# A change to a kernel

A Trainium2 kernel in raw Bass. Each change is traced through the code before it is run; then its result is given, and at the end why.

## The inputs

The reference program's inputs, by name, type and shape:

~~~text
x: float32 [8, 1024, 512]
cond_1024: float32 [8, 512]
L0_cond_base_layer: float32 [512, 512]
L0_cond_w1: float32 [512, 512]
L0_cond_b1: float32 [512]
L0_cond_w2: float32 [512, 8192]
L0_cond_b2: float32 [8192]
L0_cond_ln_g: float32 [512]
L0_cond_ln_b: float32 [512]
L1_cond_weight: float32 [512, 512]
~~~

## The kernel

This version passes the check below. Parts that the changes do not touch are left out, as marked.

~~~python
from contextlib import ExitStack
import concourse.bass as bass
from concourse import mybir
ALU = mybir.AluOpType
ACT = mybir.ActivationFunctionType
F32 = mybir.dt.float32
F32R = mybir.dt.float32r
P = 128
B = 8
T = 1024
D = 512
RANK = 8
KC = D // P
HALVES = 2
TH = T // HALVES
UNITS = 16
STORED = 5
BANKS = 4
RTMP = 2
LN_EPS = 1e-5
D_EPS = 1e-8
YS_SCALE = float(D) ** -0.5
STREAMS = 7
PAIRS = 4
RAW = 6
X_RING = 4
Q_RING = 8
FAST = (1, 2, 3, 4, 5, 6, 7)
STEPS = (("a11", "b11", 0, True), ("a12", "b21", 2, True), ("s2", "t2", 0, False), ("s3", "t3", 2, True),
         ("s1", "t1", 0, False), ("s4", "b22", 0, False), ("a22", "t4", 2, False))
X_QUARTER = {"b11": (0, 0), "b21": (0, 1), "b12": (1, 0), "b22": (1, 1)}
X_LAST = {(0, 0): "t1", (0, 1): "t4", (1, 0): "t3", (1, 1): "b22", "sum": "t2"}
X_HOME = {"b11": (0, 0), "b21": (0, 1), "b22": (1, 1), "t1": (0, 0), "t3": (1, 0), "t4": (0, 1), "t2": "sum"}
T4_SUMMED = (3, 4)
X_LOADS = (((1, 0), (0, 0), (0, 1), (1, 1)), ((0, 0), (0, 1), (1, 0), (1, 1)))
Q_HOME = {"a11": (0, 0), "a12": (0, 1), "a22": (1, 1), "s2": (0, 0), "s3": (1, 0), "s4": (0, 1), "s1": "sum"}
ORDER = (1, 3, 0, 5, 6, 7)
NO = {b: i for i, b in enumerate(ORDER)}
FIRST = 3
PAIR = (2, 4)
PAIR_SLOT = {"b11": 0, "b21": 1, "t2": 2, "t3": 3, "t1": 4, "b22": 0, "t4": 1}
PAIR_T = ("b11", "b21", "t2", "t1", "t3", "b22", "t4")
PAIR_S = ("s1", "s3", "s2", "s4")
LATE_AT = {(1, 4): (5, 0), (1, 5): (5, 1), (1, 6): (5, 2), (2, 0): (5, 3),
           (3, 4): (6, 0), (3, 5): (6, 1), (3, 6): (6, 2), (4, 0): (6, 3),
           (4, 5): (7, 0), (4, 6): (7, 1), (5, 5): (7, 2), (6, 0): (7, 3)}
RIGHT_IN = {2: 6, 4: 7}
RANK_AT = {(1, 0): (3, 0), (1, 1): (3, 1), (1, 2): (3, 2), (1, 3): (3, 3),
           (2, 1): (4, 0), (2, 2): (4, 1), (2, 3): (4, 2), (2, 4): (4, 3)}
BANK_ORDER = (0, 1, 2, 3, 5, 4, 6, 7)
W2_AFTER = {(1, 2): 7, ("pair", 1): 5, ("pair", 4): 4}
W2_HOME = (0, 1, 2, 3, 4, 5, 6, 0, 1, 2, 3, 4, 0, 1, 2, 3)
def cond_residual_kernel(nc, xT, condp, w0T, w0n, w1n, wm, w2u, b2q, out):
    ctx = ExitStack()
    with ctx:
        def sb(name, shape, dt=F32):
            return ctx.enter_context(nc.sbuf_tensor(name, shape, dt))
        def sem(name):
            return ctx.enter_context(nc.semaphore(name))
# ... lines 60 to 79 left out
        dts = sb("dts", [P, B, KC])
        dts_neg = sb("dts_neg", [P, B, KC])
# ... lines 82 to 90 left out
        d_row = nc.dram_tensor("d_row", (P, KC), F32).ap()
# ... lines 92 to 100 left out
        def pair_t(x):
            at = PAIR_SLOT[x]
            return xs[:, at] if at < X_RING else qs[:, 6:8]
        def w0_quarter(i, j):
            return w0raw[:, 2 * j:2 * j + 2, 2 * P * i:2 * P * i + 2 * P]
        s_raw = {"s1": s1_raw, "s3": w0_quarter(1, 0), "s2": w0_quarter(0, 0), "s4": w0_quarter(0, 1)}
        def w1_part(i, j, k):
            return w1s[:, 2 * i + k, 2 * P * j:2 * P * j + 2 * P]
        def pair_block(o, j):
            return base[:, PAIR[0] - 1:PAIR[1]:PAIR[1] - PAIR[0], o, 2 * P * j:2 * P * j + 2 * P]
        pairs = stream[:, 0:2].rearrange("p s (q o) n -> p (s q) o n", q=2)
# ... lines 112 to 114 left out
        tiles = [ctx.enter_context(nc.psum_tensor(f"tile{i}", [P, D], F32)) for i in range(BANKS)]
        acc2 = ctx.enter_context(nc.psum_tensor("acc2", [P, D], F32))
        spare = ctx.enter_context(nc.psum_tensor("spare", [P, D], F32))
        aux = [ctx.enter_context(nc.psum_tensor(f"aux{i}", [P, D], F32)) for i in range(2)]
# ... lines 119 to 127 left out
        stored = [sem(f"stored{i}") for i in range(PAIRS)]
# ... lines 129 to 161 left out
        tile_done = sem("tile_done")
        bank_free = sem("bank_free")
# ... lines 164 to 166 left out
        late_kept = sem("late_kept")
        ab_ready = sem("ab_ready")
        a_hi = sem("a_hi")
        a_lo = sem("a_lo")
        amk_ready = sem("amk_ready")
        bt_done = sem("bt_done")
        cols_ready = sem("cols_ready")
        c_done = sem("c_done")
        c_halved = sem("c_halved")
        c_step = sem("c_step")
        c_hi = sem("c_hi")
        c_lo = sem("c_lo")
        ac_done = sem("ac_done")
        p_summed = sem("p_summed")
        p_hi = sem("p_hi")
        p_lo = sem("p_lo")
        x_hi = sem("x_hi")
        x_lo = sem("x_lo")
        x_stepped = sem("x_stepped")
        t3_added = sem("t3_added")
        t1_added = sem("t1_added")
        t4_added = sem("t4_added")
        t4_summed = sem("t4_summed")
        dts_turned = sem("dts_turned")
        q_stepped = sem("q_stepped")
        block_out = sem("block_out")
        s_stepped = sem("s_stepped")
        s_hi = sem("s_hi")
        s_lo = sem("s_lo")
        t_scaled = sem("t_scaled")
        t_eyed = sem("t_eyed")
        t_stepped = sem("t_stepped")
        t_hi = sem("t_hi")
        t_lo = sem("t_lo")
        pair_done = sem("pair_done")
        pair_copied = sem("pair_copied")
        pair_added = sem("pair_added")
        EARLY = FIRST * KC
        x_op, q_op, tile_no, act_no, dve_no, x_used, q_used = {}, {}, {}, {}, {}, [], []
        raw_at, raw_loads, raw_after, loads, had, comes_free = {}, {}, {}, [0] * RAW, [None] * RAW, list(range(RAW))
        n_tile, n_act, n_dve = EARLY, EARLY - KC, 0
        for b in range(B):
            if b in FAST:
                for j, (q, x, _, _) in enumerate(STEPS):
                    x_op[b, x], q_op[b, q] = len(x_used), len(q_used)
                    x_used.append(n_tile + 2 * j + 2)
                    q_used.append(n_tile + 2 * j + 2)
                    for m in range(2):
                        tile_no[b, j, m] = n_tile + 2 * j + m + 1
                n_tile += 2 * len(STEPS)
                for i, name in enumerate(("a", "b", "c", "c12")):
# ... lines 218 to 249 left out
        def x_raw(b, home):
            return raw[raw_at[b, home]]
        def raw_loaded(engine, b, home):
            engine.wait_ge(x_loaded[raw_at[b, home]], 16 * raw_loads[b, home])
        def x_slot(b, x):
            return xs[:, x_op[b, x] % X_RING]
        def q_slot(b, q):
            return qs[:, q_op[b, q] % Q_RING]
        def q_raw(b, home):
            if home == "sum":
                return q_sum[:]
            i, j = home
            return base[:, (b - 1) % STORED, 2 * j:2 * j + 2, 2 * P * i:2 * P * i + 2 * P]
        def slot_of(b, name):
            return {"a": 0, "c11": 0, "b": 2 - b % 2, "c21": 2 - b % 2, "c": 1 + b % 2, "c22": 1 + b % 2, "c12": 3}[name]
        def late_fast(b):
            return KC * len([f for f in FAST if STORED <= f <= b])
        def keep(b, cc):
            return (b - 1) * KC + cc + 1
        def in_banks(b, cc):
            return (BANK_ORDER.index(b) - 1) * KC + cc + 1
        def rs_free(engine, b, kc):
            if b == 0:
                return
            if b > FIRST:
                engine.wait_ge(r_used, 3 * b)
            elif kc < KC - 1:
                engine.wait_ge(r_used, 3 * (b - 1) + kc + 1)
            else:
                engine.wait_ge(tile_done, b * KC)
        block = ctx.enter_context(nc.Block())
        @block.sync
        def _(sp):
            def load_w2(unit):
                at = W2_HOME[unit]
                if at in W2_HOME[:unit]:
                    sp.wait_ge(acc2_steps, max(u for u in range(unit) if W2_HOME[u] == at) + 1)
                elif at == 5:
                    sp.wait_ge(h_turned, 1)
                elif at == 6:
                    sp.wait_ge(h_done, 1)
                sp.dma_start(streams[at], w2u[unit]).then_inc(w2_loaded[at], 16)
            def load_x(b, h, cp):
                at = raw_at[b, (h, cp)]
                if raw_after[b, (h, cp)]:
                    sp.wait_ge(x_lo, raw_after[b, (h, cp)])
                else:
                    sp.wait_ge(acc2_steps, UNITS)
                sp.dma_start(raw[at], xT[b, h, cp]).then_inc(x_loaded[at], 16)
            sp.dma_start(cond_prm[:], condp).then_inc(cond_loaded, 16)
            sp.dma_start(w1s[:, 0], w1n[:, 0]).then_inc(w1_loaded[0], 16)
            sp.dma_start(w1s[:, 1], w1n[:, 1]).then_inc(w1_loaded[1], 16)
            sp.dma_start(w0raw[:, 1], w0T[:, 1]).then_inc(w0_loaded[1], 16)
            for kc in range(2, KC):
                sp.dma_start(w1s[:, kc], w1n[:, kc]).then_inc(w1_loaded[kc], 16)
            for kc in range(2, KC):
                sp.dma_start(w0raw[:, kc], w0T[:, kc]).then_inc(w0_loaded[kc], 16)
            sp.dma_start(wms, wm).then_inc(wm_loaded, 16)
            for unit in range(UNITS):
                load_w2(unit)
            sp.wait_ge(mask_ready, 1)
            sp.dma_start(b2s, b2q).then_inc(b2_loaded, 16)
            sp.wait_ge(t_lo, len(PAIR_T))
            sp.dma_start(w0nat, w0n).then_inc(w0n_loaded, 16)
            def store_block(b, name):
                slot = slot_of(b, name)
                h, oh = int(name[2]) - 1, int(name[1]) - 1
                sp.wait_ge(block_out, dve_no[b, name, 1])
                sp.dma_start(out[b, h, oh], pairs[:, slot]).then_inc(stored[slot], 16)
            for b in range(B):
                quarters = X_LOADS[b not in FAST]
                load_x(b, *quarters[0])
                load_x(b, *quarters[1])
                if b - 2 in FAST:
                    store_block(b - 2, "c21")
                if b - 1 in FAST:
                    store_block(b - 1, "c11")
                load_x(b, *quarters[2])
                load_x(b, *quarters[3])
                if b - 1 in FAST:
                    store_block(b - 1, "c22")
            if B - 2 in FAST:
                store_block(B - 2, "c21")
            if B - 1 in FAST:
                store_block(B - 1, "c11")
                store_block(B - 1, "c22")
                for m in range(2):
                    sp.wait_ge(block_out, dve_no[B - 1, "c21", m])
                    sp.dma_start(out[B - 1, 0, 1, :, m:m + 1],
                                 pairs[:, slot_of(B - 1, "c21"), m:m + 1]).then_inc(stored[slot_of(B - 1, "c21")], 16)
            for i in range(PAIRS):
                sp.wait_ge(stored[i], 16 * (B + (i == (slot_of(B - 1, "c21") if B - 1 in FAST else PAIRS - 1))))
        @block.gpsimd
        def _(pool):
            nc.gpsimd.memset(ones[:], 1.0).then_inc(pool_step, 1)
            nc.gpsimd.memset(base[:, 1, 2, 0:2 * P], 0.0).then_inc(pool_step, 1)
            nc.gpsimd.memset(sel3, 0.0).then_inc(pool_step, 1)
            nc.gpsimd.memset(eye4[:], 0.0).then_inc(pool_step, 1)
            pool.wait_ge(pool_step, 4)
            nc.gpsimd.affine_select(out=ident[:], in_=ones[:], compare_op=ALU.is_equal, fill=0.0, base=0,
                                    pattern=[[-1, P]], channel_multiplier=1).then_inc(consts_ready, 1)
            nc.gpsimd.affine_select(out=sel3, in_=sel3, compare_op=ALU.not_equal, fill=1.0, base=0,
                                    pattern=[[-4, 32], [-1, 4]], channel_multiplier=1).then_inc(consts_ready, 1)
            nc.gpsimd.affine_select(out=eye4[:], in_=eye4[:], compare_op=ALU.not_equal, fill=1.0, base=0,
                                    pattern=[[-1, 4], [1, 4]], channel_multiplier=0).then_inc(consts_ready, 1)
            pool.wait_ge(consts_ready, 3)
            for c in range(2):
                for g in range(2):
                    for q in range(2):
                        src = ident[:, q * 64:(q + 1) * 64].rearrange("p (r b) -> p r b", b=B)[:, :, 4 * g:4 * g + 4]
                        dst = perm[:, 2 * c + g].rearrange("p (u v r b) -> p u v r b", u=2, v=2, b=4)
                        for i in range(2):
                            at = dst[:, q, i] if c else dst[:, i, q]
                            nc.gpsimd.tensor_copy(at, src).then_inc(perm_ready, 1)
            def add_t3(b):
                raw_loaded(pool, b, (1, 0))
                nc.gpsimd.dma_start(x_raw(b, (1, 0)), xT[b, 1, 1], accum_op=ALU.add).then_inc(t3_added, 16)
            def add_t1(b):
                pool.wait_ge(x_lo, x_op[b, "b11"] + 1)
                pool.wait_ge(x_stepped, FAST.index(b) + 1)
                nc.gpsimd.dma_start(x_raw(b, (0, 0)), xT[b, 1, 0], accum_op=ALU.add).then_inc(t1_added, 16)
            def add_t4(b):
                pool.wait_ge(x_lo, x_op[b, "b21"] + 1)
                pool.wait_ge(x_stepped, FAST.index(b) + 1)
                nc.gpsimd.dma_start(x_raw(b, (0, 1)), x_raw(b, "sum"), accum_op=ALU.add).then_inc(t4_added, 16)
            def masked(b):
                if b < 4:
# ... lines 377 to 380 left out
                if at == 2:
                    pool.wait_ge(tile_done, EARLY)
                elif at > 2:
                    pool.wait_ge(ac_done, in_banks(BANK_ORDER[at - 2], KC - 1))
                nc.gpsimd.tensor_scalar(amk[:, at % 2], asq[:, b // 4].bitcast(F32), mask[:, 0, b % 4:b % 4 + 1], None,
                                        ALU.mult).then_inc(amk_ready, 1)
            pool.wait_ge(mask_ready, 1)
            masked(0)
            masked(1)
            masked(2)
            add_t3(1)
            masked(3)
            add_t1(1)
            add_t4(1)
            masked(5)
            add_t3(2)
            add_t1(2)
            add_t4(2)
            masked(4)
            add_t3(3)
            masked(6)
            add_t1(3)
            add_t3(4)
            masked(7)
            add_t1(4)
            add_t3(5)
            add_t1(5)
            add_t4(5)
            add_t3(6)
            add_t1(6)
            add_t4(6)
            add_t3(7)
            add_t1(7)
            add_t4(7)
        @block.scalar
        def _(act):
            nc.scalar.dma_start(w0raw[:, 0], w0T[:, 0]).then_inc(w0_loaded[0], 16)
            act.wait_ge(pool_step, 1)
            nc.scalar.activation(lns[:, 15, 0:1], ones[:, 0:1], ACT.Sqrt)
            def w0_high(kc):
                act.wait_ge(w0_eyed, kc + 1)
                nc.scalar.copy(w0s[:, 0, kc], w0raw[:, kc]).then_inc(w0_hi, 1)
            def r_high(b, kc):
                act.wait_ge(r_eyed, b * KC + kc + 1)
                rs_free(act, b, kc)
                nc.scalar.copy(rs[:, kc, 0], rtmp[:, kc % RTMP]).then_inc(r_hi, 1)
            def evacuate_base(b, chunks=range(KC)):
                for cc in chunks:
                    act.wait_ge(tile_done, b * KC + cc + 1)
                    nc.scalar.copy(base[:, ORDER[b] - 1, cc, :], tiles[cc][:]).then_inc(bank_free, 1)
            def w1_square(kc):
                act.wait_ge(w1_loaded[kc], 16)
                nc.scalar.activation(w1sq[:, kc], w1s[:, kc], ACT.Square).then_inc(w1sq_ready, 1)
            w0_high(0)
            r_high(0, 0)
            w1_square(0)
            act.wait_ge(ln_step, 5)
            nc.scalar.activation(lns[:, 12, 0:B], lns[:, 2, 0:B], ACT.Sqrt).then_inc(ln_root, 1)
# ... lines 439 to 447 left out
            act.wait_ge(d2_done, 1)
            nc.scalar.copy(d2_rows, aux[1][:, 0:P]).then_inc(d2_copied, 1)
            act.wait_ge(d_step, 1)
            nc.scalar.activation(lns[:, 4], lns[:, 3], ACT.Sqrt).then_inc(d_root, 1)
            nc.scalar.activation(lns[:, 15, 0:1], ones[:, 0:1], ACT.Gelu)
            act.wait_ge(h_done, 1)
            nc.scalar.copy(h_rows, aux[1][:, P:2 * P]).then_inc(h_copied, 1)
            act.wait_ge(d_step, 6)
            nc.scalar.dma_start(d_row, dinv[:, ORDER[0]]).then_inc(d_gathered, 16)
# ... lines 457 to 468 left out
            def pair_scale(x, i, j):
                for k in range(2):
                    for g, batch in enumerate(PAIR):
                        nc.scalar.activation(pair_raw[x][:, k, 2 * P * g:2 * P * g + 2 * P], w1_part(i, j, k), ACT.Copy,
                                             scale=ys[:, batch, 2 * i + k:2 * i + k + 1]).then_inc(t_scaled, 1)
            def t_high(x):
                nc.scalar.copy(pair_t(x)[:, 0], pair_raw[x]).then_inc(t_hi, 1)
            def pair_evacuate(name, j, oh, h):
                for m in range(2):
                    act.wait_ge(pair_done, 2 * j + m + 1)
                    nc.scalar.copy(pair_block(2 * oh + m, h),
                                   tiles[m][:].rearrange("p (g n) -> p g n", g=2)).then_inc(pair_copied, 1)
            act.wait_ge(r_lo, 2 * KC)
            pair_scale("b11", 0, 0)
# ... lines 483 to 527 left out
            def squared_rows(to, g, bank, n):
                act.wait_ge(perm_done, n)
                nc.scalar.copy(to[:, g], bank[:]).then_inc(squared, 1)
            def q_high(b, q):
                if b == 0:
                    act.wait_ge(tile_done, EARLY - KC + q + 1)
                    src = tiles[q][:]
                elif b in FAST:
                    if Q_HOME[q] == "sum" or q[0] == "s":
                        act.wait_ge(q_stepped, 4 * FAST.index(b) + {"s1": 1, "s3": 2, "s2": 3, "s4": 4}[q])
                    elif b < STORED:
                        act.wait_ge(p_summed, keep(b, KC - 1))
                    else:
                        act.wait_ge(late_kept, late_fast(b) - (2 if q == "a11" else 0))
                    src = q_raw(b, Q_HOME[q])
                else:
                    act.wait_ge(p_summed, keep(b, q))
                    src = base[:, b - 1, q, :]
                if q_op[b, q] >= Q_RING:
                    act.wait_ge(tile_done, q_used[q_op[b, q] - Q_RING])
                to = q_slot(b, q)[:, 0]
                if b in FAST:
                    to = to.rearrange("p (k n) -> p k n", k=2)
                nc.scalar.copy(to, src).then_inc(p_hi, 1)
            def r_scaled_ahead(b, kc):
                act.wait_ge(r_lo, NO[b] * KC + kc + 1 - RTMP)
                nc.scalar.activation(rtmp[:, kc % RTMP], w1s[:, kc], ACT.Copy,
                                     scale=ys[:, b, kc:kc + 1]).then_inc(r_scaled, 1)
# ... lines 556 to 577 left out
            def evacuate_out(b, h, o):
                slot = 2 * h + o // 2
                act.wait_ge(tile_done, tile_no[b, h, o])
                if o % 2 == 0 and b > 0:
                    act.wait_ge(stored[slot], 16 * b)
                nc.scalar.activation(pairs[:, slot, o % 2], tiles[o][:], ACT.Copy,
                                     scale=dts[:, b, o:o + 1]).then_inc(bank_free, 1)
                alone = (b, slot) == (B - 1, PAIRS - 1)
                if o % 2 == 1 or alone:
                    part = slice(o % 2, o % 2 + 1) if alone else slice(0, 2)
                    act.wait_ge(bank_free, act_no[b, h, o])
                    nc.scalar.dma_start(out[b, h, o // 2, :, part], pairs[:, slot, part]).then_inc(stored[slot], 16)
            def evacuate_block(b, name, j, oh):
                slot = slot_of(b, name)
                for m in range(2):
                    act.wait_ge(tile_done, tile_no[b, j, m])
                    if m == 0:
                        act.wait_ge(stored[slot], 16 * b)
                    o = 2 * oh + m
                    by = dts_neg if name in ("c", "c12") else dts
                    nc.scalar.activation(pairs[:, slot, m], tiles[m][:], ACT.Copy,
                                         scale=by[:, b, o:o + 1]).then_inc(bank_free, 1)
            def keep_late(b, j):
                if (b, j) in LATE_AT:
                    n, cc = LATE_AT[b, j]
                    act.wait_ge(ac_done, in_banks(n, cc))
                    nc.scalar.copy(base[:, (n - 1) % STORED, cc], ranks[cc][:]).then_inc(late_kept, 1)
            def plain_batch(b):
                n = b + 1
                x_high(b, (1, 0))
                r_high(NO[STORED], 1)
                r_high(NO[STORED], 2)
                evacuate_out(b, 0, 0)
                x_high(b, (1, 1))
                r_scaled_ahead(STORED, 3)
                evacuate_out(b, 0, 1)
                r_high(NO[STORED], 3)
                evacuate_out(b, 0, 2)
                evacuate_out(b, 0, 3)
                q_high(n, "a11")
                q_high(n, "a12")
                x_high(n, "b11")
                evacuate_out(b, 1, 0)
                x_high(n, "b21")
                evacuate_out(b, 1, 1)
                q_high(n, "s2")
                q_high(n, "s3")
                evacuate_out(b, 1, 2)
                evacuate_out(b, 1, 3)
            def store_last_quarter(b):
                act.wait_ge(bank_free, act_no[b, "c12", 1])
                nc.scalar.dma_start(out[b, 1, 0], pairs[:, 3]).then_inc(stored[3], 16)
            def fast_batch(b):
                n = b + 1
                late = RIGHT_IN.get(b)
                if b == 1:
                    x_high(b, "t2")
                    q_high(b, "s1")
                x_high(b, "t3")
                keep_late(b - 1, 6)
                evacuate_block(b, "a", 0, 0)
                q_high(b, "s4")
                q_high(b, "a22")
                if late:
                    r_high(NO[late], 0)
                    r_high(NO[late], 1)
                keep_late(b, 0)
                if late:
                    r_scaled_ahead(late, 2)
                    r_scaled_ahead(late, 3)
                x_high(b, "t1")
                if late:
                    r_high(NO[late], 2)
                    r_high(NO[late], 3)
                if b == B - 2:
                    q_high(n, "a11")
                    q_high(n, "a12")
                x_high(b, "b22")
                evacuate_block(b, "b", 2, 1)
                x_high(b, "t4")
                if n == B:
                    evacuate_block(b, "c", 4, 1)
                    evacuate_block(b, "c12", 5, 0)
                    store_last_quarter(b)
                    return
                if b < B - 2:
                    q_high(n, "a11")
                x_high(n, "b11")
                keep_late(b, 3)
                evacuate_block(b, "c", 4, 1)
                x_high(n, "b21")
                keep_late(b, 4)
                if b < B - 2:
                    q_high(n, "a12")
                evacuate_block(b, "c12", 5, 0)
                store_last_quarter(b)
                x_high(n, "t2")
                q_high(n, "s2")
                q_high(n, "s3")
                q_high(n, "s1")
                keep_late(b, 5)
                if n in RIGHT_IN:
                    r_scaled_ahead(RIGHT_IN[n], 0)
                    r_scaled_ahead(RIGHT_IN[n], 1)
            for b in range(B):
                if b in FAST:
                    fast_batch(b)
                else:
                    plain_batch(b)
        @block.vector
        def _(dve):
            small = [0]
            def step(instruction):
                small[0] += 1
                instruction.then_inc(ln_step, 1)
                dve.wait_ge(ln_step, small[0])
            turn = [0]
            def d_next(instruction):
                turn[0] += 1
                instruction.then_inc(d_step, 1)
                dve.wait_ge(d_step, turn[0])
            def row(i, n=KC * B):
                return lns[:, i, 0:n]
            def by_chunk(i):
                return lns[:, i].rearrange("p (k b) -> p k b", k=KC)
            def turned(i):
                return aux[0][:, i * P:(i + 1) * P].rearrange("p (k c) -> p k c", k=KC)[:, :, 0:B]
            def over_chunks(i):
                return lns[:, i, 0:B].rearrange("p (k b) -> p k b", k=1).to_broadcast([P, KC, B])
            def over_partitions(i):
                return row(i, B).rearrange("p (b o) -> p b o", o=1)
# ... lines 709 to 711 left out
            nc.vector.tensor_scalar(ys[:].rearrange("p b k -> p k b"), cond, YS_SCALE, None,
                                    ALU.mult).then_inc(ys_ready, 1)
            dve.wait_ge(ys_ready, 1)
            dve.wait_ge(pool_step, 2)
            nc.vector.tensor_tensor(ysq[:, :, 0:B], ys[:].rearrange("p b k -> p k b"),
                                    ys[:].rearrange("p b k -> p k b"), ALU.mult).then_inc(ysq_ready, 1)
            dve.wait_ge(sum_done, 1)
            step(nc.vector.tensor_scalar(row(0, B), aux[0][:, 0:B], 1.0 / D, None, ALU.mult))
            step(nc.vector.tensor_tensor(by_chunk(1), cond, over_chunks(0), ALU.subtract))
            nc.vector.tensor_tensor(row(5), row(1), row(1), ALU.mult).then_inc(ln_step, 1)
            small[0] += 1
            dve.wait_ge(ln_step, small[0])
            nc.vector.tensor_reduce(over_partitions(13), row(5).rearrange("p (k b) -> p b k", k=KC),
                                    mybir.AxisListType.X, ALU.add).then_inc(sum_done, 1)
            def add_two(kc):
                dve.wait_ge(w0_loaded[kc], 16)
                blk = w0raw[:, kc, kc * P:(kc + 1) * P]
                nc.vector.scalar_tensor_tensor(blk, ident[:], 2.0, blk, ALU.mult, ALU.add).then_inc(w0_eyed, 1)
            def w0_low(kc):
                dve.wait_ge(w0_hi, kc + 1)
                nc.vector.tensor_tensor(w0s[:, 1, kc], w0raw[:, kc], w0s[:, 0, kc].bitcast(F32),
                                        ALU.subtract).then_inc(w0_lo, 1)
# ... lines 734 to 744 left out
            def r_eye(b, kc):
                n = b * KC + kc
                slot = rtmp[:, kc % RTMP]
                dve.wait_ge(r_scaled, n - KC + 1)
                blk = slot[:, kc * P:(kc + 1) * P]
                nc.vector.scalar_tensor_tensor(blk, ident[:], dinv[:, ORDER[b], kc:kc + 1], blk, ALU.mult,
                                               ALU.add).then_inc(r_eyed, 1)
            def r_low(b, kc):
                dve.wait_ge(r_hi, b * KC + kc + 1)
                nc.vector.tensor_tensor(rs[:, kc, 1], rtmp[:, kc % RTMP], rs[:, kc, 0].bitcast(F32),
                                        ALU.subtract).then_inc(r_lo, 1)
            def r_build(b):
                r_scale(b, 0)
                r_scale(b, 1)
                r_low(b, 0)
                r_scale(b, 2)
                r_low(b, 1)
                r_scale(b, 3)
                r_low(b, 2)
                r_low(b, 3)
# ... lines 765 to 828 left out
            def t_low(x):
                dve.wait_ge(t_hi, PAIR_T.index(x) + 1)
                nc.vector.tensor_tensor(pair_t(x)[:, 1], pair_raw[x], pair_t(x)[:, 0].bitcast(F32),
                                        ALU.subtract).then_inc(t_lo, 1)
            def pair_eyes(x, i):
                for k in range(2):
                    for g, batch in enumerate(PAIR):
                        blk = pair_raw[x][:, k, 2 * P * g + P * k:2 * P * g + P * k + P]
                        nc.vector.scalar_tensor_tensor(blk, ident[:], dinv[:, batch, 2 * i + k:2 * i + k + 1], blk,
                                                       ALU.mult, ALU.add).then_inc(t_eyed, 1)
            def pair_less(x, i, j, what):
                for k in range(2):
                    for g, batch in enumerate(PAIR):
                        cols = slice(2 * P * g, 2 * P * g + 2 * P)
                        nc.vector.scalar_tensor_tensor(pair_raw[x][:, k, cols], w1_part(i, j, k),
                                                       ys[:, batch, 2 * i + k:2 * i + k + 1], pair_raw[what][:, k, cols],
                                                       ALU.mult, ALU.subtract).then_inc(t_stepped, 1)
            def pair_add(name, j, copied, oh, h):
                for m in range(2):
                    dve.wait_ge(pair_done, 2 * j + m + 1)
                    dve.wait_ge(pair_copied, copied + m + 1)
                    to = pair_block(2 * oh + m, h)
                    nc.vector.tensor_tensor(to, tiles[2 + m][:].rearrange("p (g n) -> p g n", g=2), to,
                                            ALU.add).then_inc(pair_added, 1)
# ... lines 853 to 901 left out
            def x_low(b, x):
                home = X_HOME[x] if b in FAST else x
                dve.wait_ge(x_hi, x_op[b, x] + 1)
                nc.vector.tensor_tensor(x_slot(b, x)[:, 1], x_raw(b, home), x_slot(b, x)[:, 0].bitcast(F32),
                                        ALU.subtract).then_inc(x_lo, 1)
            def x_sum(b):
                if raw_after[b, "sum"]:
                    dve.wait_ge(x_lo, raw_after[b, "sum"])
                raw_loaded(dve, b, (0, 0))
                dve.wait_ge(t3_added, 16 * (FAST.index(b) + 1))
                nc.vector.tensor_tensor(x_raw(b, "sum"), x_raw(b, (1, 0)), x_raw(b, (0, 0)),
                                        ALU.add).then_inc(x_stepped, 1)
            def t4_sum(b):
                dve.wait_ge(x_stepped, FAST.index(b) + 1)
                dve.wait_ge(x_lo, x_op[b, "b21"] + 1)
                nc.vector.tensor_tensor(x_raw(b, (0, 1)), x_raw(b, (0, 1)), x_raw(b, "sum"),
                                        ALU.add).then_inc(t4_summed, 1)
            def q_sums_first(b):
                if b < STORED:
                    dve.wait_ge(p_summed, keep(b, KC - 1))
                a11, a21, a22 = [q_raw(b, k) for k in ((0, 0), (1, 0), (1, 1))]
                nc.vector.tensor_tensor(q_raw(b, "sum"), a22, a21, ALU.subtract).then_inc(q_stepped, 1)
                nc.vector.tensor_tensor(a21, a11, a21, ALU.subtract).then_inc(q_stepped, 1)
            def q_sums_last(b):
# ... lines 926 to 931 left out
                nc.vector.scalar_tensor_tensor(a12, a12, -1.0, a11, ALU.mult,
                                               ALU.subtract).then_inc(q_stepped, 1)
            def columns(to, by):
                return nc.vector.tensor_tensor(to[:].rearrange("p k (r b) -> p k r b", b=B),
                                               aux[0][:, 0:KC * 64].rearrange("p (k r b) -> p k r b", k=KC, b=B),
                                               by[:].rearrange("p b (k o) -> p k o b", o=1)
                                               .to_broadcast([P, KC, RANK, B]), ALU.mult)
            dve.wait_ge(b2_loaded, 16)
            dve.wait_ge(acc2_steps, UNITS)
            nc.vector.tensor_tensor(ab, acc2[:], b2s, ALU.add).then_inc(ab_ready, 1)
            dve.wait_ge(a_hi, 2)
            nc.vector.tensor_tensor(asp[64:128, :], ab[64:128, :], asp[64:128, :].bitcast(F32),
# ... lines 944 to 952 left out
            dve.wait_ge(c_halved, 1)
            nc.vector.tensor_tensor(ct, aux[1][0:64, :], c_part, ALU.add).then_inc(c_step, 1)
            dve.wait_ge(c_hi, 1)
            nc.vector.tensor_tensor(csp[64:128, :], ct, csp[0:64, :].bitcast(F32), ALU.subtract).then_inc(c_lo, 1)
# ... lines 957 to 960 left out
            def p_sum(b, cc):
                if b == ORDER[0]:
                    dve.wait_ge(first_fixed, 3 * cc + 3)
                dve.wait_ge(ac_done, in_banks(b, cc))
                if b in PAIR:
                    dve.wait_ge(pair_copied, 8)
                    dve.wait_ge(pair_added, 6)
                else:
                    dve.wait_ge(bank_free, NO[b] * KC + cc + 1)
                nc.vector.tensor_tensor(base[:, b - 1, cc, :], ranks[cc][:], base[:, b - 1, cc, :],
                                        ALU.add).then_inc(p_summed, 1)
            def q_low(b, q):
                dve.wait_ge(p_hi, q_op[b, q] + 1)
                to, hi = q_slot(b, q)[:, 1], q_slot(b, q)[:, 0].bitcast(F32)
                if b in FAST:
                    src = q_raw(b, Q_HOME[q])
                    to, hi = [a.rearrange("p (k n) -> p k n", k=2) for a in (to, hi)]
                else:
                    src = tiles[q][:] if b == 0 else base[:, b - 1, q, :]
                nc.vector.tensor_tensor(to, src, hi, ALU.subtract).then_inc(p_lo, 1)
            def finish_block(b, name, j, part, oh):
                for m in range(2):
                    dve.wait_ge(tile_done, tile_no[b, j, m])
                    dve.wait_ge(bank_free, act_no[b, part, m])
                    to = pairs[:, slot_of(b, name), m]
                    o = 2 * oh + m
                    by = dts_neg if name == "c22" else dts
                    nc.vector.scalar_tensor_tensor(to, tiles[2 + m][:], by[:, b, o:o + 1], to, ALU.mult,
                                                   ALU.add).then_inc(block_out, 1)
            for cc in range(KC):
                q_low(0, cc)
            def plain_batch(b):
                n = b + 1
                x_low(b, (1, 0))
                r_low(NO[STORED], 1)
                r_low(NO[STORED], 2)
                x_low(b, (1, 1))
                r_eye(NO[STORED], 3)
                fix_first(2)
                r_low(NO[STORED], 3)
                fix_first(3)
                for cc in range(KC):
                    p_sum(n, cc)
                q_sums_first(n)
                q_low(n, "a11")
                q_low(n, "a12")
                q_sums_last(n)
                x_low(n, "b11")
                x_low(n, "b21")
                x_sum(n)
                q_low(n, "s2")
                q_low(n, "s3")
            def fast_pair(b):
                n = b + 1
                if b < B - 2:
                    if n >= STORED:
                        dve.wait_ge(late_kept, late_fast(n))
                    q_low(n, "a11")
                x_low(n, "b11")
                if b < FIRST:
                    x_sum(n)
                if b < B - 2:
                    q_sums_first(n)
                finish_block(b, "c22", 3, "c", 1)
                if b >= FIRST:
                    x_sum(n)
                x_low(n, "b21")
                if b < B - 2:
                    q_low(n, "a12")
                    q_sums_last(n)
                if (b, 5) in LATE_AT:
                    x_low(n, "t2")
                    q_low(n, "s2")
                    q_low(n, "s3")
                    q_low(n, "s1")
                    finish_block(b, "c21", 6, "b", 1)
                else:
                    finish_block(b, "c21", 6, "b", 1)
                    x_low(n, "t2")
                    q_low(n, "s2")
                    q_low(n, "s3")
                    q_low(n, "s1")
            def fast_batch(b):
                n = b + 1
                late = RIGHT_IN.get(b)
                if b == 1:
                    p_sum(2, 0)
                    p_sum(2, 1)
                    x_low(b, "t2")
                    q_low(b, "s1")
                x_low(b, "t3")
                if late:
                    r_eye(NO[late], 0)
                    r_eye(NO[late], 1)
                q_low(b, "s4")
                q_low(b, "a22")
                if late:
                    r_low(NO[late], 0)
                    r_low(NO[late], 1)
                finish_block(b, "c11", 1, "a", 0)
                if b == 1:
                    p_sum(2, 2)
                    p_sum(2, 3)
                elif b == 2:
                    p_sum(4, 0)
                if late:
                    r_eye(NO[late], 2)
                    r_eye(NO[late], 3)
                x_low(b, "t1")
                if late:
                    r_low(NO[late], 2)
                    r_low(NO[late], 3)
                if b == 1:
                    p_sum(3, 0)
                    p_sum(3, 1)
                elif b == 2:
                    p_sum(4, 1)
                elif b == 3:
                    p_sum(4, 2)
                    p_sum(4, 3)
                if b == B - 2:
                    dve.wait_ge(late_kept, late_fast(n))
                    q_sums_first(n)
                    q_low(n, "a11")
                    q_low(n, "a12")
                    q_sums_last(n)
                if b in T4_SUMMED:
                    t4_sum(b)
                x_low(b, "b22")
                if b == 1:
                    p_sum(3, 2)
                    p_sum(3, 3)
                x_low(b, "t4")
                if n < B:
                    fast_pair(b)
                else:
                    finish_block(b, "c22", 3, "c", 1)
                    finish_block(b, "c21", 6, "b", 1)
            for b in range(B):
                if b in FAST:
                    fast_batch(b)
                else:
                    plain_batch(b)
        @block.tensor
        def _(pe):
            pe.wait_ge(pool_step, 1)
            def warm_up(n):
                for _ in range(n):
                    nc.tensor.matmul(tiles[BANKS - 1][:, 0:P], ones[:], ones[:], start=True, stop=True)
            def narrow(at, small, wide, ready=None):
                for kc in range(KC):
                    if ready:
                        pe.wait_ge(ready, kc + 1)
                    for g in range(KC):
                        last = nc.tensor.matmul(aux[1][32 * g:32 * g + 32, at * P:(at + 1) * P], small[:, kc],
                                                wide[:, kc, g * P:(g + 1) * P], start=kc == 0, stop=kc == KC - 1,
                                                skip_group_check=True)
                return last
            warm_up(6)
            pe.wait_ge(ln_step, 1)
            nc.tensor.matmul(aux[0][:, 0:B], ones[:], lns[:, 14, 0:B], start=True, stop=True).then_inc(sum_done, 1)
            warm_up(5)
            pe.wait_ge(sum_done, 2)
            nc.tensor.matmul(aux[0][:, 64:64 + B], ones[:], lns[:, 13, 0:B], start=True,
                             stop=True).then_inc(sum_done, 1)
            warm_up(6)
            units = [0]
            def w2_unit():
# ... lines 1129 to 1132 left out
                for g in range(4):
                    last = nc.tensor.matmul(acc2[32 * g:32 * g + 32, :], hz[:, u // 4, u % 4], streams[W2_HOME[u]][:, g, :],
                                            start=u == 0, stop=True, skip_group_check=True)
                last.then_inc(acc2_steps, 1)
            def first_base(between):
                for kc in range(KC):
                    for u, v in ((0, 0), (1, 0), (0, 1)):
# ... lines 1140 to 1146 left out
                        for cc in range(KC):
# ... lines 1148 to 1150 left out
                            if kc == KC - 1 and v:
                                last.then_inc(tile_done, 1)
                        if kc < KC - 1 and v:
                            last.then_inc(r_used, 1)
                        between(kc, u, v)
            def base_tiles(b, between):
                for kc in range(KC):
                    pe.wait_ge(r_lo, b * KC + kc + 1)
                    for cc in range(KC):
                        if kc == 0:
                            pe.wait_ge(bank_free, b * KC + cc + 1 - BANKS)
                        cols = slice(cc * P, (cc + 1) * P)
                        for u, v in ((0, 0), (0, 1), (1, 0)):
# ... lines 1164 to 1166 left out
                        if kc == KC - 1:
                            last.then_inc(tile_done, 1)
                        elif cc == KC - 1:
                            last.then_inc(r_used, 1)
                    between(b, kc)
            def rank_free(b, cc):
                was = BANK_ORDER[BANK_ORDER.index(b) - 1]
                if was >= STORED:
                    pe.wait_ge(late_kept, late_fast(was) - KC + cc + 1)
                elif was:
                    pe.wait_ge(p_summed, keep(was, cc))
                elif cc == KC - 1:
                    pe.wait_ge(first_fixed, 3 * KC)
            def rank_tile(b, cc, start=True):
                at = BANK_ORDER.index(b)
                pe.wait_ge(amk_ready, at + 1)
                return nc.tensor.matmul((ranks[cc] if b else tiles[cc])[:], amk[:, at % 2, cc * P:(cc + 1) * P],
                                        csq[:, b // 4], start=start, stop=True)
            def rank(b, cc):
                rank_free(b, cc)
                rank_tile(b, cc).then_inc(ac_done, 1)
# ... lines 1188 to 1199 left out
            def permute(bank, which, rows):
                nc.tensor.matmul(bank[:], perm[:, which], rows, start=True, stop=True).then_inc(perm_done, 1)
# ... lines 1202 to 1227 left out
            def pair_left(q, u, k, m):
                if q[0] == "s":
                    return qs[:, PAIR_S.index(q), u, 2 * P * k + P * m:2 * P * k + P * m + P]
                i, j = int(q[1]) - 1, int(q[2]) - 1
                return w0s[:, u, 2 * j + k, 2 * P * i + P * m:2 * P * i + P * m + P]
# ... lines 1233 to 1256 left out
            def with_chain(kc):
                if kc == 0:
# ... lines 1259 to 1264 left out
                    for i in range(2):
                        for g in range(2):
                            c = 2 * g + i
                            last = nc.tensor.matmul(aux[1][64 * g:64 * g + 64, c * P:(c + 1) * P], dib[:, c],
                                                    ident[:], start=False, stop=True, skip_group_check=True)
                    last.then_inc(c_done, 1)
                    pe.wait_ge(a_lo, 1)
                    permute(acc2, 0, asp)
# ... lines 1273 to 1278 left out
            for kc in range(KC):
# ... lines 1280 to 1282 left out
                for cc in range(KC):
# ... lines 1284 to 1292 left out
                    if kc == KC - 1:
                        rank_tile(0, cc, start=False).then_inc(tile_done, 1)
                    elif cc == KC - 1:
                        last.then_inc(r_used, 1)
                with_chain(kc)
            def bank_ready(b, j, m):
                at = j + m
                if b == 0:
                    pe.wait_ge(p_lo, at + 1)
                elif b - 1 in FAST:
                    pe.wait_ge(*((bank_free, act_no[b - 1, "c12", at]) if at < 2
                                 else (block_out, dve_no[b - 1, "c21", at - 2])))
                else:
                    pe.wait_ge(bank_free, act_no[b - 1, 1, at])
            def plain_batch(b):
                n = b + 1
                for h in range(HALVES):
                    for o in range(KC):
                        if h == 0:
                            bank_ready(b, o, 0)
                        else:
                            pe.wait_ge(bank_free, act_no[b, 0, o])
                        cols = slice(o * P, (o + 1) * P)
                        for cc in range(KC):
                            if o == 0:
                                pe.wait_ge(x_lo, x_op[b, (h, cc // 2)] + 1)
                                if h == 0:
                                    pe.wait_ge(p_lo, q_op[b, cc] + 1)
                            for u, v in ((0, 0), (0, 1), (1, 0)):
                                last = nc.tensor.matmul(tiles[o][:], q_slot(b, cc)[:, u, cols],
                                                        x_slot(b, (h, cc // 2))[:, v, cc % 2],
                                                        start=cc == 0 and (u, v) == (0, 0),
                                                        stop=cc == KC - 1 and (u, v) == (1, 0))
                        last.then_inc(tile_done, 1)
                        rank(h + 1, o)
            given = {2: "a", 3: "c11", 4: "b", 5: "c", 6: "c22"}
            def fast_batch(b):
                n = b + 1
                for j, (q, x, bank, opens) in enumerate(STEPS):
                    pe.wait_ge(x_lo, x_op[b, x] + 1)
                    pe.wait_ge(p_lo, q_op[b, q] + 1)
                    for m in range(2):
                        if j < 2:
                            bank_ready(b, bank, m)
                        elif bank == 0:
                            pe.wait_ge(bank_free, act_no[b, given[j], m])
                        else:
                            pe.wait_ge(block_out, dve_no[b, given[j], m])
                        for k in range(2):
                            cols = slice(k * 2 * P + m * P, k * 2 * P + (m + 1) * P)
                            for u, v in ((0, 0), (0, 1), (1, 0)):
                                last = nc.tensor.matmul(tiles[bank + m][:], q_slot(b, q)[:, u, cols],
                                                        x_slot(b, x)[:, v, k],
                                                        start=opens and k == 0 and (u, v) == (0, 0),
                                                        stop=k == 1 and (u, v) == (1, 0), skip_group_check=True)
                        last.then_inc(tile_done, 1)
                    if (b, j) in RANK_AT:
                        rank(*RANK_AT[b, j])
                    if (b, j) in LATE_AT:
                        late_base(*LATE_AT[b, j])
            for b in range(B):
                if b in FAST:
                    fast_batch(b)
                else:
                    plain_batch(b)
def kernel(**inputs):
    import numpy as np
    import concourse.bacc as bacc
    from concourse.bass_utils import run_bass_kernel_spmd
    def chunked(a):
        return np.ascontiguousarray(a.reshape(KC, P, -1).transpose(1, 0, 2))
    def columns(a):
        return np.ascontiguousarray(a.reshape(KC, P).T)
    a = {k: np.asarray(v) for k, v in inputs.items()}
    x = a["x"].reshape(B, HALVES, TH, 2, 2, P)
    x = np.ascontiguousarray(x.transpose(0, 1, 3, 5, 4, 2))
    w2 = a["L0_cond_w2"].reshape(KC, P, 2, D, 2, 4)[:, :, ::-1]
    w2 = np.ascontiguousarray(w2.transpose(5, 0, 1, 2, 4, 3)).reshape(UNITS, P, 4, D)
    b2 = a["L0_cond_b2"].reshape(2, D, RANK)[::-1].transpose(0, 2, 1).reshape(16, 1, D)
# ... lines 1372 to 1384 left out
    aps = {k: nc.dram_tensor(f"in_{k}", v.shape, F32, kind="ExternalInput").ap() for k, v in arrays.items()}
    out = nc.dram_tensor("out", (B, HALVES, 2, P, 2, TH), F32, kind="ExternalOutput").ap()
# ... lines 1387 to 1390 left out
~~~

## The check

Each version is built for the chip and then run in the instruction-level simulator with its race detector on. The run must end, and the outputs must be finite and agree with the reference within bounds. A version can fail by a data race, a semaphore race, a deadlock, NaN or inf, wrong values, a read of memory that it has not written, or a refusal by the build. The simulator fills memory that was never written with NaN and refuses most reads of bytes that still belong to an earlier tile.

## Change 1, to the kernel above

~~~diff
--- before.py
+++ after.py
@@ -31,7 +31,7 @@
 X_QUARTER = {"b11": (0, 0), "b21": (0, 1), "b12": (1, 0), "b22": (1, 1)}
 X_LAST = {(0, 0): "t1", (0, 1): "t4", (1, 0): "t3", (1, 1): "b22", "sum": "t2"}
 X_HOME = {"b11": (0, 0), "b21": (0, 1), "b22": (1, 1), "t1": (0, 0), "t3": (1, 0), "t4": (0, 1), "t2": "sum"}
-T4_SUMMED = (3, 4)
+T4_SUMMED = (3, 4, 7)
 X_LOADS = (((1, 0), (0, 0), (0, 1), (1, 1)), ((0, 0), (0, 1), (1, 0), (1, 1)))
 Q_HOME = {"a11": (0, 0), "a12": (0, 1), "a22": (1, 1), "s2": (0, 0), "s3": (1, 0), "s4": (0, 1), "s1": "sum"}
 ORDER = (1, 3, 0, 5, 6, 7)
@@ -190,6 +190,8 @@
         dts_turned = sem("dts_turned")
         q_stepped = sem("q_stepped")
         block_out = sem("block_out")
+        half_done = sem("half_done")
+        half_out = sem("half_out")
         s_stepped = sem("s_stepped")
         s_hi = sem("s_hi")
         s_lo = sem("s_lo")
@@ -333,12 +335,13 @@
             if B - 1 in FAST:
                 store_block(B - 1, "c11")
                 store_block(B - 1, "c22")
-                for m in range(2):
-                    sp.wait_ge(block_out, dve_no[B - 1, "c21", m])
-                    sp.dma_start(out[B - 1, 0, 1, :, m:m + 1],
-                                 pairs[:, slot_of(B - 1, "c21"), m:m + 1]).then_inc(stored[slot_of(B - 1, "c21")], 16)
+                last = slot_of(B - 1, "c21")
+                sp.wait_ge(block_out, dve_no[B - 1, "c21", 0])
+                sp.dma_start(out[B - 1, 0, 1, :, 0], pairs[:, last, 0]).then_inc(stored[last], 16)
+                sp.wait_ge(block_out, dve_no[B - 1, "c21", 1])
+                sp.dma_start(out[B - 1, 0, 1, :, 1, TH // 2:TH], pairs[:, last, 1, TH // 2:TH]).then_inc(stored[last], 16)
             for i in range(PAIRS):
-                sp.wait_ge(stored[i], 16 * (B + (i == (slot_of(B - 1, "c21") if B - 1 in FAST else PAIRS - 1))))
+                sp.wait_ge(stored[i], 16 * (B + 2 * (i == slot_of(B - 1, "c21"))))
         @block.gpsimd
         def _(pool):
             nc.gpsimd.memset(ones[:], 1.0).then_inc(pool_step, 1)
@@ -411,7 +414,6 @@
             add_t4(6)
             add_t3(7)
             add_t1(7)
-            add_t4(7)
         @block.scalar
         def _(act):
             nc.scalar.dma_start(w0raw[:, 0], w0T[:, 0]).then_inc(w0_loaded[0], 16)
@@ -659,6 +661,9 @@
                     evacuate_block(b, "c", 4, 1)
                     evacuate_block(b, "c12", 5, 0)
                     store_last_quarter(b)
+                    act.wait_ge(half_out, 1)
+                    last = slot_of(b, "c21")
+                    nc.scalar.dma_start(out[b, 0, 1, :, 1, 0:TH // 2], pairs[:, last, 1, 0:TH // 2]).then_inc(stored[last], 16)
                     return
                 if b < B - 2:
                     q_high(n, "a11")
@@ -987,6 +992,17 @@
                     by = dts_neg if name == "c22" else dts
                     nc.vector.scalar_tensor_tensor(to, tiles[2 + m][:], by[:, b, o:o + 1], to, ALU.mult,
                                                    ALU.add).then_inc(block_out, 1)
+            def finish_last(b):
+                for m, i in ((0, None), (1, 0), (1, 1)):
+                    part = slice(0, TH) if i is None else slice(i * TH // 2, (i + 1) * TH // 2)
+                    if i == 0:
+                        dve.wait_ge(half_done, 1)
+                    else:
+                        dve.wait_ge(tile_done, tile_no[b, 6, m])
+                    dve.wait_ge(bank_free, act_no[b, "b", m])
+                    to = pairs[:, slot_of(b, "c21"), m, part]
+                    nc.vector.scalar_tensor_tensor(to, tiles[2 + m][:, part], dts[:, b, 2 + m:3 + m], to, ALU.mult,
+                                                   ALU.add).then_inc(half_out if i == 0 else block_out, 1)
             for cc in range(KC):
                 q_low(0, cc)
             def plain_batch(b):
@@ -1073,9 +1089,8 @@
                 if b == 1:
                     p_sum(3, 0)
                     p_sum(3, 1)
-                elif b == 2:
+                elif b == 3:
                     p_sum(4, 1)
-                elif b == 3:
                     p_sum(4, 2)
                     p_sum(4, 3)
                 if b == B - 2:
@@ -1095,7 +1110,7 @@
                     fast_pair(b)
                 else:
                     finish_block(b, "c22", 3, "c", 1)
-                    finish_block(b, "c21", 6, "b", 1)
+                    finish_last(b)
             for b in range(B):
                 if b in FAST:
                     fast_batch(b)
@@ -1338,13 +1353,18 @@
                             pe.wait_ge(bank_free, act_no[b, given[j], m])
                         else:
                             pe.wait_ge(block_out, dve_no[b, given[j], m])
-                        for k in range(2):
-                            cols = slice(k * 2 * P + m * P, k * 2 * P + (m + 1) * P)
-                            for u, v in ((0, 0), (0, 1), (1, 0)):
-                                last = nc.tensor.matmul(tiles[bank + m][:], q_slot(b, q)[:, u, cols],
-                                                        x_slot(b, x)[:, v, k],
-                                                        start=opens and k == 0 and (u, v) == (0, 0),
-                                                        stop=k == 1 and (u, v) == (1, 0), skip_group_check=True)
+                        halves = 2 if (b, j, m) == (B - 1, len(STEPS) - 1, 1) else 1
+                        for i in range(halves):
+                            part = slice(i * TH // halves, (i + 1) * TH // halves)
+                            for k in range(2):
+                                cols = slice(k * 2 * P + m * P, k * 2 * P + (m + 1) * P)
+                                for u, v in ((0, 0), (0, 1), (1, 0)):
+                                    last = nc.tensor.matmul(tiles[bank + m][:, part], q_slot(b, q)[:, u, cols],
+                                                            x_slot(b, x)[:, v, k, part],
+                                                            start=opens and k == 0 and (u, v) == (0, 0),
+                                                            stop=k == 1 and (u, v) == (1, 0), skip_group_check=True)
+                            if i < halves - 1:
+                                last.then_inc(half_done, 1)
                         last.then_inc(tile_done, 1)
                     if (b, j) in RANK_AT:
                         rank(*RANK_AT[b, j])
~~~

### Trace

1. The diff, hunk by hunk.
- `T4_SUMMED` gains 7: `t4_sum(7)` runs on Vector on batch 7's raw x quarter (0, 1) and its "sum".
- New semaphores `half_done` and `half_out`.
- Sync's tail: the last c21 goes out as m=0 whole and m=1 columns 256:512. The final wait becomes `16 * (B + 2 * (i == slot))`.
- GpSimd loses `add_t4(7)`.
- Scalar in batch 7 waits for `half_out` and stores m=1 columns 0:256.
- New `finish_last` on Vector, reading `tiles[2]` and then two halves of `tiles[3]`.
- `p_sum(4, 1)` moves from batch 2 to batch 3.
- Batch 7 calls `finish_last`.
- The last PE tile (b=7, j=6, m=1) is split into two 256-column halves, with `half_done` after the first.

2. `T4_SUMMED` and `add_t4(7)`. The add of "sum" into quarter (0, 1) moves from GpSimd's accumulating DMA to Vector. `t4_sum` waits for `x_stepped` >= 7 and for `x_lo` of b21. The first means that the sum is written. The second follows `x_hi` of b21, so both old readers are done. Vector calls `t4_sum(7)` under `if b in T4_SUMMED`, before `x_low(b, "b22")`, so it is performed once. The semaphore chosen for t4 is in `x_high`, whose lines are left out. The printed calls of `add_t4` are now 1, 2, 5 and 6, and exactly 3, 4 and 7 are summed, so the two sets match. Could "sum" or quarter (0, 1) be reloaded too early? No batch follows 7. The other reader of "sum", t2, only reads it.

3. `p_sum(4, 1)`. Does its increment keep its rank? `keep(4, 1)` = 3*4+2 = 14. Batch 2 still does `p_sum(4, 0)` as number 13, and batch 3 now does 14, 15 and 16. No other `p_sum` falls between, so the numbering holds. Its waits are `ac_done` >= `in_banks(4, 1)` = 4*4+2 = 18, made in batch 2 at `(2, 2): (4, 1)`, and the `pair_copied` and `pair_added` totals.

4. Can the delay close a cycle? `rank_free(6, 1)` has `was` = 4, so it would wait for `p_summed` >= 14 at `(3, 5): (6, 1)`; `late_base` itself is left out. Vector in batch 3 reaches `p_sum(4, 1)` after `x_low(3, "t1")`. That needs only `x_hi` of t1 and comes before x b22, the operand of step 5. Scalar's next `x_high(3, "b22")` has no printed dependence on `p_sum(4, 1)`. At step 4, (6, 0) needs only 13. The consumer of all of batch 4, `q_sums_first(4)`, waits for 16 in `fast_pair(3)`, after these sums. No cycle shows in the printed lines.

5. Count of the stores. `slot_of(7, "c21")` = 2 - 1 = 1. Slot 1 receives one store in each batch 0 to 6, so 7, and then three in batch 7: two from Sync and one from Scalar. The total is 10 stores, or 160, and the wait is 16*(8+2) = 160. The other slots have 8 stores, 128, as waited. Earlier waits on `stored[1]`, the last being `16 * 7` in `evacuate_block(7, "b", ...)`, come before any of the three stores can start, because `finish_last` needs that block. Increments of two DMA queues mix only before the final full total, so no intermediate value is relied on.

6. Who writes each stored part? `finish_last` increments `block_out` for (0, None) and (1, 1), two as before, so `dve_no` for c21 m=0 and m=1 still name those. `half_out` is incremented for (1, 0). Scalar waits for `half_out` >= 1 and reads `pairs[:, 1, 1, 0:256]`. Sync reads columns 256:512 after the last `block_out`. The ranges are disjoint and together cover [P, 512]. The DMA shapes are [P, 512] and [P, 256] on both sides.

7. Does Scalar's new wait hang? Its last work comes before the wait: `evacuate_block` for "c" and "c12", then the c12 store. Vector needs from it x_hi t4, "b" and "c", all issued earlier. PE's half needs x and q of step 6 and `block_out` of c22 m=1, which Vector produces before `finish_last`. There is no deadlock.

8. Accumulation in the split. `STEPS[6]` is `("a22", "t4", 2, False)`, so `start` is false throughout and no written bits are cleared. Each 256-column half gets 2 k * 3 = 6 matmuls added to bits set by j=1 and j=3. The widths of destination and moving operand are both 256. Operand `x_slot(b, x)[:, v, k, part]` selects the same columns. The values add up correctly.

9. Vector's operands. For c21, o = 2 + m and `dts[:, b, 2 + m:3 + m]` equals the old scalar with oh=1. The instruction has one PSUM input and writes fp32 to SBUF. `bank_free` for "b" m=1 covers the Scalar-written block. All are legal.

10. The bank under the split. `bank + m` = 2 + 1 = 3, so both halves lie in `tiles[3]`, a [128, 512] fp32 tensor: 2048 bytes, one whole bank. PE runs i=0: 6 matmuls into columns 0:256, the last with `then_inc(half_done, 1)`. It then goes straight to i=1: 6 matmuls into columns 256:512. There is no wait between the two, since the `block_out` wait stands before the loop over i. Vector at (1, 0) has `dve.wait_ge(half_done, 1)`, already-met `bank_free`, and then reads `tiles[3][:, 0:256]` on all 128 partitions.

11. Does any line order that read against PE's second half? Vector waits for `tile_done` of m=1 only at (1, 1), after the read. PE waits for nothing from Vector. The two are concurrent. The byte ranges are disjoint, so no stale value follows from overlap of addresses. The Trainium skill's PSUM page, however, states that two engines on the same bank and 32-partition quadrant collide even at disjoint columns, and that PSUM must be guarded by bank, not by address. All four quadrants are shared here.

12. Could timing keep them apart? Vector does m=0 first, 512 elements, which starts after `tile_done` of m=0 while PE works on the first half of m=1. Its read of the first half can then start while the six second-half matmuls run. Even if Vector came late, no semaphore would make it so. Before the change, `finish_block` waited for `tile_done` of the full tile, which ordered the read after every PE write of the bank.

13. Weighing. The counts, the values, the moved sum and the split stores close. The one open fault is the unordered pair on bank 3: PE writes `tiles[3][:, 256:512]` while Vector reads `tiles[3][:, 0:256]` in batch 7. It is expected to be reported as a PSUM bank conflict, under the data races. The remaining doubt is whether the detector looks at banks or only at bytes; by bytes alone the version would pass.

Verdict before the run: it fails with a data race (chance of passing: 27 in 100).

### Result

The version failed with a data race.

~~~text
PsumBankConflict: PSUM bank conflict (core 0): DVE READ(tile3) and the earlier PE WRITE(tile3) both use PSUM bank 3, partitions 0-31, and nothing orders them: the earlier instruction is PE instruction #1227 and engine DVE is only synchronized with PE instructions through #1221.
Prior Instruction I-3448 :  PE Matmult out=[dt.float32@tile3_set+256:[[512, 128], [1, 256]]] in=[dt.float32r@xs_set+768:[[8192, 128], [1, 256]], dt.float32r@qs_set+4992:[[8192, 128], [1, 128]]] start_tensor_calc=False stop_tensor_calc=True tile_size=(128, 128) tile_position=(0, 0)  update:S[tile_done]++1
Current Instruction I-1822 : DVE TensorScalarPtr wait:S[bank_free]>=68 out=[dt.float32@stream_set+1536:[[8192, 128], [1, 256]]] in=[dt.float32@tile3_set:[[512, 128], [1, 256]], dt.float32@dts_set+31:[[32, 128], [1, 1]], dt.float32@stream_set+1536:[[8192, 128], [1, 256]]] op0=AluOpType.mult reverse0=False op1=AluOpType.add reverse1=False apply_transpose=False is_tensor_scalar_addr=False is_scalar_tensor_tensor=True is_tensor_tensor_scan=False negate_second_output=False  update:S[half_out]++1
~~~

## Trying a fix

Steps 10 and 11 found this: I-3448 (PE #1227) closes the second half at `tile3_set+256`; I-1822 is Vector's `half_out` read at `tile3_set`. `half_done` reaches only #1221, leaving six matmuls unordered. Moving them to `spare` removes the shared bank and keeps the early start.

~~~diff
--- before.py
+++ after.py
@@ -994,7 +994,10 @@
                                                    ALU.add).then_inc(block_out, 1)
             def finish_last(b):
-                for m, i in ((0, None), (1, 0), (1, 1)):
+                for m, i, bank in ((0, None, tiles[2]), (1, 0, tiles[3]), (1, 1, tiles[3]), (1, 1, spare)):
+                    whole = i is None or bank is spare
                     part = slice(0, TH) if i is None else slice(i * TH // 2, (i + 1) * TH // 2)
-                    if i == 0:
+                    if bank is spare:
+                        dve.wait_ge(half_out, 2)
+                    if not whole:
                         dve.wait_ge(half_done, 1)
                     else:
@@ -1002,6 +1005,6 @@
                     dve.wait_ge(bank_free, act_no[b, "b", m])
                     to = pairs[:, slot_of(b, "c21"), m, part]
-                    nc.vector.scalar_tensor_tensor(to, tiles[2 + m][:, part], dts[:, b, 2 + m:3 + m], to, ALU.mult,
-                                                   ALU.add).then_inc(half_out if i == 0 else block_out, 1)
+                    nc.vector.scalar_tensor_tensor(to, bank[:, part], dts[:, b, 2 + m:3 + m], to, ALU.mult,
+                                                   ALU.add).then_inc(block_out if whole else half_out, 1)
             for cc in range(KC):
                 q_low(0, cc)
@@ -1357,10 +1360,11 @@
                         for i in range(halves):
                             part = slice(i * TH // halves, (i + 1) * TH // halves)
+                            to = spare if i else tiles[bank + m]
                             for k in range(2):
                                 cols = slice(k * 2 * P + m * P, k * 2 * P + (m + 1) * P)
                                 for u, v in ((0, 0), (0, 1), (1, 0)):
-                                    last = nc.tensor.matmul(tiles[bank + m][:, part], q_slot(b, q)[:, u, cols],
+                                    last = nc.tensor.matmul(to[:, part], q_slot(b, q)[:, u, cols],
                                                             x_slot(b, x)[:, v, k, part],
-                                                            start=opens and k == 0 and (u, v) == (0, 0),
+                                                            start=(opens or i > 0) and k == 0 and (u, v) == (0, 0),
                                                             stop=k == 1 and (u, v) == (1, 0), skip_group_check=True)
                             if i < halves - 1:
~~~

PE leaves `tiles[3]` after `half_done`. Vector adds step 3's second half from there, waits for `half_out` >= 2, then adds `spare` after `tile_done`; `block_out` still rises twice. Earlier uses of `spare` likely end before Vector's `late_kept` wait for batch 7, and `p_lo` orders PE after it. The remaining risk is an unprinted use of `spare` or a fault hidden in the tail stores. A pass is likely. Chance of passing: 87 in 100.

The patched version passed the check.

The run confirms that `spare` separates the early read from PE's second half; the patched version was not run on a chip. The patch cures the conflict and keeps the early read and split stores. It gives up one accumulation in PSUM: Vector adds step 3's and step 6's second halves separately, with one more instruction. That `spare` is free rests on left-out lines, as "likely" admits. Waiting for the `tile_done` of m=1 before the first read of `tiles[3]` would also mend it, without the overlap.

## Why change 1 failed

The rule, in the message and in the Trainium skill's PSUM page, is that two engines sharing a bank and quadrant must be ordered even at disjoint columns. Before the change, `finish_block` gave that order by waiting for the `tile_done` of the whole tile.

A chip would be harmed where the accesses overlap: that page gives `PSUM_COLLISION`, status 1004, and mostly wrong data for the colliding reader.

The trace in hindsight. The forecast was right, and steps 10 and 11 decided it.

Step 8 is false in "added to bits set by j=1 and j=3". `STEPS[3]` is `("s3", "t3", 2, True)`, so its first matmul into bank 3 clears the bits of `j` = 1; the bits met at `j` = 6 come from `j` = 3 alone. The sum is still sound.

The result settles step 13's doubt: for two engines in PSUM, the detector judges by bank and partitions, not bytes. Steps 2 and 4 leaned on the left-out `x_high` and `late_base`. The trace named no second fault, and the patched version showed none.

To carry over. When a PSUM tile is split so that one engine can use a part while another still works on the rest, check that the two parts lie in different banks or quadrants, or that a wait orders the two accesses; disjoint columns of one bank and quadrant do not suffice.
